# Ordering of the GpSimd tap-spreading copies against neighbouring GpSimd work in a fused group-norm and circular-convolution kernel

A Trainium2 kernel in raw Bass, reviewed for correctness before it was run.

## The reference

~~~python
import numpy as np
import jax
import jax.numpy as jnp
def _softmax(x, axis=-1):
    return jax.nn.softmax(x, axis=axis)
def _gelu(x):
    return jax.nn.gelu(x, approximate=True)
def _silu(x):
    return jax.nn.silu(x)
def _sigmoid(x):
    return jax.nn.sigmoid(x)
def _layernorm(x, axis=-1, eps=1e-5):
    m = jnp.mean(x, axis=axis, keepdims=True)
    v = jnp.var(x, axis=axis, keepdims=True)
    return (x - m) / jnp.sqrt(v + eps)
def _scatter_add(tgt, idx, src, axis=0):
    return tgt.at[idx].add(src)
def _segment_sum(src, seg, n):
    return jax.ops.segment_sum(src, seg, n)
kernel_name = 'mk_conv_preact_d1_conv_nchw384_624409'
def setup_inputs(seed: int = 0):
    np.random.seed(seed)
    _w = jnp.asarray
    def _rec_inputs():
        import jax
        import jax.numpy as jnp
        _gk = jax.random.key(seed)
        x = -0.0001476 + 0.9999 * jax.random.normal(jax.random.fold_in(_gk, 1), (32, 384, 56, 56), jnp.float32)
        return x
    x = _rec_inputs()
    def _L0_conv_setup():
        import jax, jax.numpy as jnp
        import numpy as np
        B, C, H, W = (32, 384, 56, 56)
        key = jax.random.key(seed)
        k1, k2, k3 = jax.random.split(key, 3)
        x = jax.random.normal(k1, (B, C, H, W), dtype=jnp.float32)
        weight = jax.random.normal(k2, (C, 1, H, 1), dtype=jnp.float32) * 0.02
        bias = jax.random.normal(k3, (C,), dtype=jnp.float32)
        return {'x': x, 'weight': weight, 'bias': bias}
    _L0_conv_all = _L0_conv_setup()
    _L0_conv_in = {k: v for k, v in _L0_conv_all.items() if k in ('weight', 'bias', )}
    del _L0_conv_all
    return {
        "x": x,
        "L0_conv_weight": _L0_conv_in["weight"],
        "L0_conv_bias": _L0_conv_in["bias"],
    }
def reference(x, L0_conv_weight, L0_conv_bias):
    import jax
    import jax.numpy as jnp
    def _L0_conv_ref(x, weight, bias):
        import jax, jax.numpy as jnp
        import numpy as np
        B, C, H, W = (32, 384, 56, 56)
        x_cat = jnp.concatenate([x, x[:, :, :-1, :]], axis=2)
        out = jax.lax.conv_general_dilated(x_cat, weight, window_strides=(1, 1), padding='VALID', dimension_numbers=('NCHW', 'OIHW', 'NCHW'), feature_group_count=x.shape[1])
        return out + bias[None, :, None, None]
    def _gn(v, G=32, eps=1e-5):
        B_, C_, H_, W_ = v.shape
        g = v.reshape(B_, G, C_ // G, H_, W_)
        m = jnp.mean(g, axis=(2, 3, 4), keepdims=True)
        s = jnp.var(g, axis=(2, 3, 4), keepdims=True)
        return ((g - m) / jnp.sqrt(s + eps)).reshape(v.shape)
    def _ln_c(v, eps=1e-6):
        m = jnp.mean(v, axis=1, keepdims=True)
        s = jnp.var(v, axis=1, keepdims=True)
        return (v - m) / jnp.sqrt(s + eps)
    def _ln_t(v, eps=1e-5):
        m = jnp.mean(v, axis=-1, keepdims=True)
        s = jnp.var(v, axis=-1, keepdims=True)
        return (v - m) / jnp.sqrt(s + eps)
    def _to_tokens(v):
        B_, C_, H_, W_ = v.shape
        return v.reshape(B_, C_, H_ * W_).transpose(0, 2, 1)
    def _from_tokens(t, like):
        B_, C_, H_, W_ = like.shape
        return t.transpose(0, 2, 1).reshape(B_, C_, H_, W_)
    x = x + _L0_conv_ref(_gn(x), L0_conv_weight, L0_conv_bias)
    return x
_drawn_inputs = setup_inputs
def setup_inputs(seed=0):
    import zlib
    import numpy as np
    out = dict(_drawn_inputs(seed))
    spreads = {}
    factors = {}
    for name, (base, spread) in spreads.items():
        noise = np.random.default_rng([zlib.crc32(name.encode()), seed]).standard_normal(out[name].shape)
        drawn = base * np.exp(spread * noise) if base else spread * noise
        out[name] = jnp.asarray(drawn.astype(out[name].dtype))
    for name, factor in factors.items():
        out[name] = (out[name] * factor).astype(out[name].dtype)
    return out
~~~

## The kernel before

This version failed with a data race:

~~~text
RaceCondition: Serialization hazard (Pool instruction with Q7 core 4 writing SBUF partitions 64-79 then Pool instruction with Q7 core 0 writing SBUF partitions 64-79): the earlier instruction is Pool instruction #38 and engine Pool is only synchronized with Pool instructions through #37 when the current instruction issues; two Q7 cores both reading, or both writing, the same 16 SBUF partitions at the same time can corrupt data and hang the Pool engine (seen on trn2 hardware). Make the Pool engine wait for the earlier instruction's completion before it issues the current one.
Earlier instruction:
I-775 :  PL TensorTensor wait:S[pool_link]>=29 out=[dt.float32@shift_set:[[32, 128], [1, 8]]] in=[dt.float32@nmean_set:[[32, 128], [1, 8]], dt.float32@rstd_set:[[32, 128], [1, 8]]] op=AluOpType.mult  update:S[coef_ready]++1
Current instruction:
I-778 :  PL TensorCopy wait:S[runs_zeroed]>=1 out=[dt.float32@runs_set+197376:[[3072, 32], [1, 672]]] in=[dt.float32@raw_set:[[672, 32], [1, 672]]] 
~~~

~~~python
import itertools
from contextlib import ExitStack
import concourse.bass as bass
from concourse import mybir
ALU = mybir.AluOpType
ACT = mybir.ActivationFunctionType
AXIS = mybir.AxisListType
F32 = mybir.dt.float32
B, C, H, W = 32, 384, 56, 56
GROUPS = 32
CG = C // GROUPS
EPS = 1e-5
PAR = 2
P = 128
SIDE = P // PAR
EDGE = SIDE - H
DATA = PAR * H
BP = 8
HALVES = 2
CH = CG // HALVES
ROW = CH * W
FREE = BP * ROW
N = BP * W
UNITS = GROUPS * B // (PAR * BP)
PER_GROUP = UNITS // GROUPS
COUNT = CG * H * W
SUBS = HALVES * BP * 2
BLOCK = SIDE * CG
RUN = H * CG
TAPS = PAR * BLOCK
SKIP = EDGE * CG
QUAD = 32
TURN = (H - QUAD) * CG
PER_CHUNK = P // QUAD
CHUNKS = GROUPS // PER_CHUNK
XS = 6
NS = 2
RS = 4
BANKS = 6
KEEP = 4
LEAD_STATS = 3
LEAD_COEF = 2
LEAD_NORM = 1
DVE_CH = (0, 2, 4, 6, 8, 10)
ACT_CH = (1, 3, 5, 7, 9, 11)
def through(channels, u, c):
    return u * len(channels) + sum(k <= c for k in channels)
def build(nc, x, taps, bias, out):
    with ExitStack() as ctx:
        def sb(name, shape):
            return ctx.enter_context(nc.sbuf_tensor(name, shape, F32))
        def psum(name, shape):
            return ctx.enter_context(nc.psum_tensor(name, shape, F32))
        def sem(name):
            return ctx.enter_context(nc.semaphore(name))
        xt = sb("xt", [P, XS, HALVES, FREE])
        xn = sb("xn", [P, NS, HALVES, FREE])
        kept = sb("kept", [P, KEEP, N])
        raw = sb("raw", [P, RUN])
        runs = sb("runs", [P, 2, TAPS])
        bias_all = sb("bias_all", [P, C])
        neg_mean = sb("neg_mean", [P, P])
        avg = sb("avg", [P, P])
        avg_dev = sb("avg_dev", [P, P])
        eps = sb("eps", [P, 1])
        warm = sb("warm", [P, 1])
        three_halves = sb("three_halves", [P, BP])
        st = sb("st", [P, RS, HALVES, BP, 6])
        mpart = sb("mpart", [P, BP, 2])
        msum = sb("msum", [P, RS, BP])
        nmean = sb("nmean", [P, RS, BP])
        dev = sb("dev", [P, RS, SUBS])
        var = sb("var", [P, RS, BP])
        std = sb("std", [P, RS, BP])
        r0 = sb("r0", [P, RS, BP])
        hv = sb("hv", [P, BP])
        newt = sb("newt", [P, BP])
        rstd = sb("rstd", [P, RS, BP])
        shift = sb("shift", [P, RS, BP])
        conv = [psum(f"conv{p}", [P, 512]) for p in range(BANKS)]
        p_mean = psum("p_mean", [P, 512])
        p_var = psum("p_var", [P, 512])
        x_loaded = [[sem(f"x_loaded{s}_{h}") for h in range(HALVES)] for s in range(XS)]
        out_stored = [[sem(f"out_stored{s}_{h}") for h in range(HALVES)] for s in range(XS)]
        taps_loaded = sem("taps_loaded")
        taps_spread = sem("taps_spread")
        bias_loaded = sem("bias_loaded")
        consts_set = sem("consts_set")
        runs_zeroed = sem("runs_zeroed")
        taps_laid = sem("taps_laid")
        pool_link = sem("pool_link")
        stats_ready = sem("stats_ready")
        msum_ready = sem("msum_ready")
        mean_ready = sem("mean_ready")
        nmean_ready = sem("nmean_ready")
        dev_ready = sem("dev_ready")
        pvar_ready = sem("pvar_ready")
        var_ready = sem("var_ready")
        std_ready = sem("std_ready")
        r0_ready = sem("r0_ready")
        coef_ready = sem("coef_ready")
        norm_ready = sem("norm_ready")
        conv_ready = sem("conv_ready")
        dve_taken = sem("dve_taken")
        act_evicted = sem("act_evicted")
        pool_added = sem("pool_added")
        def channel_of(tile, slot, c):
            half = tile[0:P, slot, c // CH, :].rearrange("k (b c w) -> k b c w", b=BP, c=CH)
            return half[:, :, c % CH, :]
        def bias_of(u, c):
            k = u // PER_GROUP * CG + c
            return bias_all[:, k:k + 1]
        def kept_of(u, c):
            return kept[:, (through(ACT_CH, u, c) - 1) % KEEP, :].rearrange("k (b w) -> k b w", b=BP)
        def bank(c):
            return conv[c % BANKS][:, 0:N]
        def bank_bw(c):
            return bank(c).rearrange("k (b w) -> k b w", b=BP)
        block = ctx.enter_context(nc.Block())
        @block.sync
        def _(sp):
            def load(n, h):
                if n >= UNITS:
                    return
                if n >= XS:
                    sp.wait_ge(out_stored[n % XS][h], 16 * (n // XS))
                sp.dma_start(xt[:, n % XS, h, :], x[n, :, h, :]).then_inc(x_loaded[n % XS][h], 16)
            def load_taps(j):
                if j > 0:
                    sp.wait_ge(taps_spread, PER_CHUNK * j)
                sp.dma_start(raw[:], taps[j]).then_inc(taps_loaded, 16)
            def store(u, h):
                last = (h + 1) * CH - 1
                sp.wait_ge(dve_taken, through(DVE_CH, u, last))
                sp.wait_ge(pool_added, through(ACT_CH, u, last))
                sp.dma_start(out[u, :, h, :], xt[EDGE:EDGE + DATA, u % XS, h, :]).then_inc(out_stored[u % XS][h], 16)
            for h in range(HALVES):
                load(0, h)
            for h in range(HALVES):
                load(1, h)
            load_taps(0)
            sp.dma_start(bias_all[:], bias.broadcast_to([P, C])).then_inc(bias_loaded, 16)
            for n in range(2, XS):
                for h in range(HALVES):
                    load(n, h)
            for u in range(UNITS):
                for h in range(HALVES):
                    store(u, h)
                    j = u // (PER_CHUNK * PER_GROUP) + 1
                    if h == 1 and u % (PER_CHUNK * PER_GROUP) == (PER_CHUNK - 1) * PER_GROUP and j < CHUNKS:
                        load_taps(j)
                    if u >= 1:
                        load(u - 1 + XS, h)
            for s in range(XS):
                for h in range(HALVES):
                    sp.wait_ge(out_stored[s][h], 16 * len(range(s, UNITS, XS)))
        @block.gpsimd
        def _(pool):
            link = itertools.count(1)
            def chained(ins):
                ins.then_inc(pool_link, 1)
                pool.wait_ge(pool_link, next(link))
            chained(nc.gpsimd.memset(neg_mean[:], -1.0 / (H * SUBS // BP)))
            chained(nc.gpsimd.memset(avg[:], 1.0 / COUNT))
            chained(nc.gpsimd.memset(avg_dev[:], 1.0 / (H * SUBS // BP)))
            for m in (neg_mean, avg, avg_dev):
                chained(nc.gpsimd.memset(m[:, 0:EDGE], 0.0))
                chained(nc.gpsimd.memset(m[:, EDGE + DATA:P], 0.0))
                for first in (EDGE, SIDE):
                    cols = m[:, first:first + H]
                    chained(nc.gpsimd.affine_select(out=cols, in_=cols, compare_op=ALU.is_ge, fill=0.0,
                                                    base=-first, pattern=[[0, H]], channel_multiplier=1))
                    chained(nc.gpsimd.affine_select(out=cols, in_=cols, compare_op=ALU.is_ge, fill=0.0,
                                                    base=first + H - 1, pattern=[[0, H]], channel_multiplier=-1))
            nc.gpsimd.memset(three_halves[:], 1.5).then_inc(consts_set, 1)
            pool.wait_ge(consts_set, 2)
            def add_means(n):
                r = n % RS
                pool.wait_ge(stats_ready, n + 1)
                chained(nc.gpsimd.tensor_tensor(
                    mpart[:], st[:, r, 0, :, :].rearrange("k b (e f) -> k b e f", e=2)[:, :, :, 1],
                    st[:, r, 1, :, :].rearrange("k b (e f) -> k b e f", e=2)[:, :, :, 1], ALU.add))
                nc.gpsimd.tensor_tensor(msum[:, r, :], mpart[:, :, 0], mpart[:, :, 1], ALU.add
                                        ).then_inc(msum_ready, 1)
            def deviations(n):
                r = n % RS
                pool.wait_ge(nmean_ready, n + 1)
                d = dev[:, r, :].rearrange("k (h b e) -> k h b e", h=HALVES, b=BP)
                for h in range(HALVES):
                    means = st[:, r, h, :, :].rearrange("k b (e f) -> k b e f", e=2)[:, :, :, 1]
                    nm = nmean[:, r, :].rearrange("k (b o) -> k b o", o=1).broadcast_to([P, BP, 2])
                    ins = nc.gpsimd.tensor_tensor(d[:, h], means, nm, ALU.add)
                    ins.then_inc(pool_link, 1)
                    top = next(link)
                pool.wait_ge(pool_link, top)
                nc.gpsimd.tensor_tensor(dev[:, r, :], dev[:, r, :], dev[:, r, :], ALU.mult).then_inc(dev_ready, 1)
            def newton(n):
                r = n % RS
                pool.wait_ge(var_ready, n + 1)
                chained(nc.gpsimd.tensor_scalar(hv[:], var[:, r, :], EPS, -0.5, ALU.add, ALU.mult))
                pool.wait_ge(r0_ready, n + 1)
                chained(nc.gpsimd.tensor_tensor(newt[:], r0[:, r, :], r0[:, r, :], ALU.mult))
                chained(nc.gpsimd.tensor_tensor(newt[:], newt[:], hv[:], ALU.mult))
                chained(nc.gpsimd.tensor_tensor(newt[:], newt[:], three_halves[:], ALU.add))
                chained(nc.gpsimd.tensor_tensor(rstd[:, r, :], newt[:], r0[:, r, :], ALU.mult))
                nc.gpsimd.tensor_tensor(shift[:, r, :], nmean[:, r, :], rstd[:, r, :], ALU.mult
                                        ).then_inc(coef_ready, 1)
            def spread(g):
                if g % PER_CHUNK == 0:
                    pool.wait_ge(taps_loaded, 16 * (g // PER_CHUNK + 1))
                if g >= 2:
                    pool.wait_ge(conv_ready, (g - 1) * PER_GROUP * CG)
                else:
                    pool.wait_ge(runs_zeroed, 1)
                q = g % PER_CHUNK * QUAD
                near = runs[SIDE:SIDE + QUAD, g % 2, BLOCK:BLOCK + RUN]
                far = runs[SIDE + QUAD:P, g % 2, BLOCK:BLOCK + RUN]
                nc.gpsimd.tensor_copy(near, raw[q:q + QUAD, :])
                nc.gpsimd.tensor_copy(far[:, 0:RUN - TURN], raw[q:q + QUAD, TURN:RUN])
                nc.gpsimd.tensor_copy(far[:, RUN - TURN:RUN], raw[q:q + QUAD, 0:TURN]).then_inc(taps_spread, 1)
            def add_x(u, c):
                pool.wait_ge(act_evicted, through(ACT_CH, u, c))
                cell = channel_of(xt, u % XS, c)
                nc.gpsimd.tensor_tensor(cell, cell, kept_of(u, c), ALU.add).then_inc(pool_added, 1)
            for n in range(LEAD_COEF):
                add_means(n)
                deviations(n)
                newton(n)
                spread(n)
            add_means(LEAD_COEF)
            for u in range(UNITS):
                n = u + LEAD_COEF
                add_x(u, ACT_CH[0])
                if n < UNITS:
                    deviations(n)
                for c in ACT_CH[1:4]:
                    add_x(u, c)
                if n < UNITS:
                    newton(n)
                add_x(u, ACT_CH[4])
                if n + 1 < UNITS:
                    add_means(n + 1)
                add_x(u, ACT_CH[5])
                g = u // PER_GROUP + 1
                if u % PER_GROUP == 1 and 2 <= g < GROUPS:
                    spread(g)
        @block.vector
        def _(dve):
            nc.vector.memset(eps[:], EPS).then_inc(consts_set, 1)
            nc.vector.memset(runs[:], 0.0).then_inc(runs_zeroed, 1)
            def stats(n, k0, k1):
                for k in range(k0, k1):
                    h, b = k // BP, k % BP
                    if b == 0:
                        dve.wait_ge(x_loaded[n % XS][h], 16 * (n // XS) + 16)
                    ins = nc.vector.bn_stats(st[:, n % RS, h, b, :], xt[0:P, n % XS, h, b * ROW:(b + 1) * ROW])
                if k1 == HALVES * BP:
                    ins.then_inc(stats_ready, 1)
            def lay_out(g):
                dve.wait_ge(taps_spread, g + 1)
                side = runs[SIDE:P, g % 2, BLOCK:BLOCK + RUN]
                nc.vector.tensor_copy(runs[0:SIDE, g % 2, SKIP:RUN], side[:, SKIP:RUN])
                nc.vector.tensor_copy(runs[0:SIDE, g % 2, RUN:BLOCK], side[:, 0:SKIP]).then_inc(taps_laid, 1)
            def add_vars(n):
                dve.wait_ge(pvar_ready, n + 1)
                parts = p_var[:, n % RS * SUBS:(n % RS + 1) * SUBS]
                nc.vector.tensor_reduce(var[:, n % RS, :], parts.rearrange("k (h b e) -> k b h e", h=HALVES, b=BP),
                                        AXIS.XY, ALU.add).then_inc(var_ready, 1)
            def invert(n):
                dve.wait_ge(std_ready, n + 1)
                nc.vector.reciprocal(r0[:, n % RS, :], std[:, n % RS, :]).then_inc(r0_ready, 1)
            def take(u, c):
                dve.wait_ge(conv_ready, u * CG + c + 1)
                cell = channel_of(xt, u % XS, c)
                nc.vector.scalar_tensor_tensor(out=cell, in0=bank_bw(c), scalar=bias_of(u, c), in1=cell,
                                               op0=ALU.add, op1=ALU.add).then_inc(dve_taken, 1)
            ALL = HALVES * BP
            stats(0, 0, ALL)
            stats(1, 0, ALL // 2)
            add_vars(0)
            stats(1, ALL // 2, ALL * 3 // 4)
            invert(0)
            stats(1, ALL * 3 // 4, ALL)
            lay_out(0)
            stats(2, 0, ALL // 2)
            add_vars(1)
            stats(2, ALL // 2, ALL * 3 // 4)
            invert(1)
            stats(2, ALL * 3 // 4, ALL)
            dve.wait_ge(bias_loaded, 16)
            ends = (3, 6, 8, 11, 13, 16)
            for u in range(UNITS):
                for k, c in enumerate(DVE_CH):
                    if u + LEAD_STATS < UNITS:
                        stats(u + LEAD_STATS, ends[k - 1] if k else 0, ends[k])
                    take(u, c)
                    if k == 1 and u % PER_GROUP == PER_GROUP - 1 and u + 1 < UNITS:
                        lay_out((u + 1) // PER_GROUP)
                    if u + LEAD_COEF < UNITS:
                        if k == 3:
                            add_vars(u + LEAD_COEF)
                        if k == 4:
                            invert(u + LEAD_COEF)
        @block.scalar
        def _(act):
            def negmean(n):
                act.wait_ge(mean_ready, n + 1)
                nc.scalar.copy(nmean[:, n % RS, :], p_mean[:, n % RS * BP:(n % RS + 1) * BP]
                               ).then_inc(nmean_ready, 1)
            def root(n):
                act.wait_ge(var_ready, n + 1)
                nc.scalar.activation(std[:, n % RS, :], var[:, n % RS, :], ACT.Sqrt, bias=eps[:, 0:1]
                                     ).then_inc(std_ready, 1)
            def normalize(n, b0, b1):
                if b0 == 0:
                    act.wait_ge(coef_ready, n + 1)
                    if n >= NS:
                        act.wait_ge(conv_ready, (n - NS + 1) * CG)
                for b in range(b0, b1):
                    part = slice(b * ROW, (b + 1) * ROW)
                    ins = nc.scalar.activation(xn[:, n % NS, :, part], xt[0:P, n % XS, :, part], ACT.Identity,
                                               scale=rstd[:, n % RS, b:b + 1], bias=shift[:, n % RS, b:b + 1])
                if b1 == BP:
                    ins.then_inc(norm_ready, 1)
            def evict(u, c):
                act.wait_ge(conv_ready, u * CG + c + 1)
                if through(ACT_CH, u, c) > KEEP:
                    act.wait_ge(pool_added, through(ACT_CH, u, c) - KEEP)
                nc.scalar.activation(kept_of(u, c), bank_bw(c), ACT.Identity, bias=bias_of(u, c)
                                     ).then_inc(act_evicted, 1)
            act.wait_ge(consts_set, 2)
            nc.scalar.activation(warm[:], eps[:], ACT.Sqrt)
            negmean(0)
            root(0)
            negmean(1)
            normalize(0, 0, 2)
            root(1)
            normalize(0, 2, BP)
            act.wait_ge(bias_loaded, 16)
            for u in range(UNITS):
                n, m = u + LEAD_NORM, u + LEAD_COEF
                if n < UNITS:
                    normalize(n, 0, 2)
                evict(u, ACT_CH[0])
                if m < UNITS:
                    negmean(m)
                if n < UNITS:
                    normalize(n, 2, 4)
                evict(u, ACT_CH[1])
                if n < UNITS:
                    normalize(n, 4, 5)
                evict(u, ACT_CH[2])
                if n < UNITS:
                    normalize(n, 5, 7)
                evict(u, ACT_CH[3])
                if m < UNITS:
                    root(m)
                if n < UNITS:
                    normalize(n, 7, BP)
                for c in ACT_CH[4:]:
                    evict(u, c)
        @block.tensor
        def _(pe):
            def mean(n):
                pe.wait_ge(msum_ready, n + 1)
                nc.tensor.matmul(p_mean[:, n % RS * BP:(n % RS + 1) * BP], neg_mean[:], msum[:, n % RS, :],
                                 start=True, stop=True).then_inc(mean_ready, 1)
            def variance(n):
                r = n % RS
                dst = p_var[:, r * SUBS:(r + 1) * SUBS]
                squares = st[:, r].rearrange("k h b (e f) -> k (h b e) f", e=2)[:, :, 2]
                pe.wait_ge(dev_ready, n + 1)
                nc.tensor.matmul(dst, avg[:], squares, start=True, stop=False)
                nc.tensor.matmul(dst, avg_dev[:], dev[:, r, :], start=False, stop=True).then_inc(pvar_ready, 1)
            def convolve(u, c):
                if c == 0:
                    pe.wait_ge(norm_ready, u + 1)
                    if u % PER_GROUP == 0:
                        pe.wait_ge(taps_laid, u // PER_GROUP + 1)
                before = u * CG + c - BANKS
                if before >= 0:
                    v, k = before // CG, before % CG
                    if k in DVE_CH:
                        pe.wait_ge(dve_taken, through(DVE_CH, v, k))
                    else:
                        pe.wait_ge(act_evicted, through(ACT_CH, v, k))
                lay = runs[:, u // PER_GROUP % 2, :].rearrange("k (m c) -> k m c", c=CG)
                nc.tensor.matmul(bank(c), lay[:, :, c], channel_of(xn, u % NS, c), start=True, stop=True
                                 ).then_inc(conv_ready, 1)
            pe.wait_ge(consts_set, 2)
            for n in range(LEAD_COEF):
                mean(n)
                variance(n)
            for u in range(UNITS):
                n = u + LEAD_COEF
                for c in range(CG):
                    convolve(u, c)
                    if n < UNITS:
                        if c == 2:
                            mean(n)
                        if c == 5:
                            variance(n)
def kernel(x, L0_conv_weight, L0_conv_bias):
    import numpy as np
    import concourse.bacc as bacc
    from concourse.bass_utils import run_bass_kernel_spmd
    x = np.asarray(x)
    xs = x.reshape(PER_GROUP, BP, PAR, GROUPS, HALVES, CH, H, W).transpose(3, 0, 2, 6, 4, 1, 5, 7)
    xs = np.ascontiguousarray(xs).reshape(UNITS, PAR, H, HALVES, FREE)
    padded = np.zeros((UNITS, P, HALVES, FREE), np.float32)
    padded[:, EDGE:SIDE] = np.roll(xs[:, 0], -EDGE, axis=1)
    padded[:, SIDE:SIDE + H] = xs[:, 1]
    w = np.asarray(L0_conv_weight).reshape(GROUPS, CG, H)
    lag = (np.arange(QUAD)[:, None] - np.arange(H)[None, :]) % H
    ws = np.ascontiguousarray(np.take(w, lag, axis=2).transpose(0, 2, 3, 1).reshape(CHUNKS, P, RUN))
    bs = np.ascontiguousarray(np.asarray(L0_conv_bias).reshape(1, C))
    nc = bacc.Bacc("TRN2", target_bir_lowering=False, num_devices=1)
    arrays = {"x": padded, "taps": ws, "bias": bs}
    aps = [nc.dram_tensor(k, a.shape, F32, kind="ExternalInput").ap() for k, a in arrays.items()]
    out = nc.dram_tensor("out", (UNITS, DATA, HALVES, FREE), F32, kind="ExternalOutput").ap()
    build(nc, *aps, out)
    got = run_bass_kernel_spmd(nc, [arrays], core_ids=[0]).results[0]["out"]
    got = got.reshape(UNITS, PAR, H, HALVES, FREE)
    got = np.stack([np.roll(got[:, 0], EDGE, axis=1), got[:, 1]], axis=1)
    got = got.reshape(GROUPS, PER_GROUP, PAR, H, HALVES, BP, CH, W).transpose(1, 5, 2, 0, 4, 6, 3, 7)
    return np.ascontiguousarray(got).reshape(B, C, H, W)
~~~

## The change

The kernel normalizes x by group, applies a circular convolution along H as a matmul against a banded tap matrix, and adds bias and residual. GpSimd builds each group's tap matrix by copying 32-partition slices of `raw` into the upper half of `runs`, and VectorE mirrors them into the lower half. The change orders these partition-shifting copies against every GpSimd instruction around them. The copies are chained through `pool_link`, preceded by a wait on the last coefficient or residual add, and followed by a wait on `taps_spread`, so no two Q7 cores touch the same 16 partitions at once.

~~~diff
--- before.py
+++ after.py
@@ -214,19 +214,21 @@
                     pool.wait_ge(runs_zeroed, 1)
                 q = g % PER_CHUNK * QUAD
                 near = runs[SIDE:SIDE + QUAD, g % 2, BLOCK:BLOCK + RUN]
                 far = runs[SIDE + QUAD:P, g % 2, BLOCK:BLOCK + RUN]
-                nc.gpsimd.tensor_copy(near, raw[q:q + QUAD, :])
-                nc.gpsimd.tensor_copy(far[:, 0:RUN - TURN], raw[q:q + QUAD, TURN:RUN])
+                chained(nc.gpsimd.tensor_copy(near, raw[q:q + QUAD, :]))
+                chained(nc.gpsimd.tensor_copy(far[:, 0:RUN - TURN], raw[q:q + QUAD, TURN:RUN]))
                 nc.gpsimd.tensor_copy(far[:, RUN - TURN:RUN], raw[q:q + QUAD, 0:TURN]).then_inc(taps_spread, 1)
+                pool.wait_ge(taps_spread, g + 1)
             def add_x(u, c):
                 pool.wait_ge(act_evicted, through(ACT_CH, u, c))
                 cell = channel_of(xt, u % XS, c)
                 nc.gpsimd.tensor_tensor(cell, cell, kept_of(u, c), ALU.add).then_inc(pool_added, 1)
             for n in range(LEAD_COEF):
                 add_means(n)
                 deviations(n)
                 newton(n)
+                pool.wait_ge(coef_ready, n + 1)
                 spread(n)
             add_means(LEAD_COEF)
             for u in range(UNITS):
                 n = u + LEAD_COEF
@@ -242,8 +244,9 @@
                     add_means(n + 1)
                 add_x(u, ACT_CH[5])
                 g = u // PER_GROUP + 1
                 if u % PER_GROUP == 1 and 2 <= g < GROUPS:
+                    pool.wait_ge(pool_added, through(ACT_CH, u, ACT_CH[5]))
                     spread(g)
         @block.vector
         def _(dve):
             nc.vector.memset(eps[:], EPS).then_inc(consts_set, 1)
~~~

## The check

The check is the build for the chip, then a run in the instruction-level simulator with its race detector on. The run must end, and the outputs must be finite and agree with the reference within bounds. The ways it can end:

A. it passes
B. a data race: two accesses to the same memory (SBUF, PSUM or DRAM) that nothing orders, a PSUM bank conflict among them
C. a semaphore race: a wait that different increments can meet, or an increment or clear that is not ordered with a wait and can change what the wait sees
D. deadlock or hang: instructions wait on each other for ever, whether the build finds the cycle, the simulator stops, or the run times out
E. NaN or inf turns up in an output or on the way
F. wrong values: finite, but they differ from the reference by more than the check allows
G. a read of memory that was never written or still holds another tile's data, or an access out of bounds
H. the build refuses the kernel: no space, an operand or instruction that the hardware rules do not allow, or a check of the builder such as low-precision accumulation
I. the chip stops the program with an error

## The review, before the run

**The reported hazard.** In the lead-in, `pool.wait_ge(coef_ready, n + 1)` covers the `shift` multiply, the last Pool instruction before `spread(n)`. Copies one and two go through `chained`, and copy three is covered by `pool.wait_ge(taps_spread, g + 1)`. In the main loop, `pool.wait_ge(pool_added, through(ACT_CH, u, ACT_CH[5]))` waits for 6(u+1), which the last `add_x` supplies. The unchained `msum` add precedes that `add_x` on every core, so it is covered too. `taps_spread` rises by one per spread and g runs 0, 1, 2, …, so g+1 is exact. The hazard is closed.

**Where `spread` sits against `lay_out`.** This place deserves the least trust. UNITS = 64 and PER_GROUP = 2.
- Pool calls `spread(g)` with `g = u // PER_GROUP + 1` at odd u and g ≥ 2. The first call is u = 3, g = 2, after `add_x(3, 11)`.
- VectorE calls `lay_out((u + 1) // PER_GROUP)` at odd u when `k == 1`. At u = 1 this is `lay_out(1)`, fed by the lead-in's `spread(1)`. At u = 3 it is `lay_out(2)`, right after `take(3, 2)`, and it waits for `taps_spread` ≥ 3.

The third increment needs Pool to pass `add_x(3, 11)`:
- `add_x(3, 11)` waits for `act_evicted` ≥ 24, which is `evict(3, 11)`.
- `evict(3, 11)` waits for `conv_ready` ≥ 48.
- PE issues in order, so `convolve(3, 10)` must run first. There `before` = 36 + 10 − 6 = 40, giving v = 3, k = 4. PE waits for `dve_taken` ≥ 18 + 3 = 21.
- VectorE at `lay_out(2)` has issued 18 + 2 = 20 takes. `take(3, 4)` comes after the wait it is stuck on.

The cycle is VectorE waiting on Pool, Pool on ScalarE, ScalarE on PE, and PE on VectorE. `conv_ready` stops at 46 and `taps_spread` at 2. Nothing else increments these semaphores. The added waits do not cause this: the earlier version has the same order but stopped at the first spread.

**Can anything fail before u = 3?**
- `xt`: `load` waits on `out_stored`, and `store` waits on `dve_taken` and `pool_added`. `normalize` and `bn_stats` reads are covered through `conv_ready`. Safe.
- `xn`: two slots, rewritten after `conv_ready` ≥ (n−1)·12. Safe.
- `kept`: `evict` waits for `pool_added` four back. Safe.
- `conv` banks: each is reused only after its own take or evict. Safe.
- `p_mean`: `mean(n+1)` follows `deviations(n)`, hence `negmean(n)`. No bank clash.
- `p_var`: `variance(n+1)` follows `newton(n)`, hence `add_vars(n)`. Safe.
- `st`, `dev`, `var`, `std`, `r0`, `rstd`, `shift` and `nmean`: four slots, with the old readers ordered through later stages. Safe.
- `raw`: one DMA per chunk, reloaded after `taps_spread` ≥ 4j. `runs` is zeroed before the first spread.
- Lead-in and units 0 to 2: the waits resolve. `lay_out(0)` and `lay_out(1)` have their spreads, and `variance(2)` needs only `add_x(0, 1)` before it.

**Values.** `neg_mean` and `avg_dev` use 1/224, with 224·168 = 37632 = COUNT. The turn by 24 columns in `far` matches (32+k−m) mod 56. The side-0 layout matches the rolled rows. Padding partitions normalize to zero, because the masked matrices make their mean and `shift` zero. Taps are finite there.

**Space.** SBUF is about 200 KB per partition, PSUM uses all eight banks, and the earlier version already built with the same allocations.

Chances: A 3%, B 6%, C 1%, D 87%, E 0.5%, F 1%, G 0.5%, H 0.5%, I 0.5%.

Forecast: D

## The result

The version deadlocked.

~~~text
DeadlockException: Deadlock detected!
simulate(): machine quiescent with 28 timeline(s) still parked — deadlock:
  core 0 I-3381: parked on SemWait { wait: SyncWait { sync_type: semaphore, id: 125, ant_name: Some("taps_spread"), wait_mode: sem_ge_imm, wait_value: Some(3), wait_reg: None }, receive_overhead_ns: 7 }
  core 0 I-3382: parked on DeviceAcquire { device: Engine { engine: DVE, component: WAIT_STAGE }, role: OTHER, parts: DeviceParts { mask: 65535, mode: 0 } }
  core 0 I-3383: parked on DeviceAcquire { device: Engine { engine: DVE, component: WAIT_STAGE }, role: OTHER, parts: DeviceParts { mask: 65535, mode: 0 } }
  core 0 I-3384: parked on DeviceAcquire { device: Engine { engine: DVE, component: WAIT_STAGE }, role: OTHER, parts: DeviceParts { mask: 65535, mode: 0 } }
  core 0 I-3386: parked on DeviceAcquire { device: Engine { engine: DVE, component: WAIT_STAGE }, role: OTHER, parts: DeviceParts { mask: 65535, mode: 0 } }
  core 0 I-3388: parked on DeviceAcquire { device: Engine { engine: DVE, component: WAIT_STAGE }, role: OTHER, parts: DeviceParts { mask: 65535, mode: 0 } }
  core 0 I-3389: parked on DeviceAcquire { device: Engine { engine: DVE, component: WAIT_STAGE }, role: OTHER, parts: DeviceParts { mask: 65535, mode: 0 } }
  core 0 I-3390: parked on DeviceAcquire { device: Engine { engine: DVE, component: WAIT_STAGE }, role: OTHER, parts: DeviceParts { mask: 65535, mode: 0 } }
  core 0 I-3392: parked on DeviceAcquire { device: Engine { engine: DVE, component: WAIT_STAGE }, role: OTHER, parts: DeviceParts { mask: 65535, mode: 0 } }
  core 0 I-3398: parked on DeviceAcquire { device: Engine { engine: DVE, component: ISSUE_QUEUE }, role: OTHER, parts: DeviceParts { mask: 65535, mode: 0 } }
  core 0 I-5608: parked on SemWait { wait: SyncWait { sync_type: semaphore, id: 137, ant_name: Some("var_ready"), wait_mode: sem_ge_imm, wait_value: Some(6), wait_reg: None }, receive_overhead_ns: 8 }
  core 0 I-5609: parked on DeviceAcquire { device: Engine { engine: Activation, component: WAIT_STAGE }, role: OTHER, parts: DeviceParts { mask: 65535, mode: 0 } }
  core 0 I-5611: parked on DeviceAcquire { device: Engine { engine: Activation, component: WAIT_STAGE }, role: OTHER, parts: DeviceParts { mask: 65535, mode: 0 } }
  core 0 I-7644: parked on DeviceAcquire { device: Engine { engine: PE, component: WAIT_STAGE }, role: OTHER, parts: DeviceParts { mask: 65535, mode: 0 } }
  core 0 I-7644: parked on SemWait { wait: SyncWait { sync_type: semaphore, id: 143, ant_name: Some("dve_taken"), 
~~~

## The repair

A later version passed the same check. Against the failing version:

~~~diff
--- before.py
+++ after.py
@@ -56,7 +56,7 @@
         xt = sb("xt", [P, XS, HALVES, FREE])
         xn = sb("xn", [P, NS, HALVES, FREE])
         kept = sb("kept", [P, KEEP, N])
-        raw = sb("raw", [P, RUN])
+        raw = sb("raw", [P, 2, RUN])
         runs = sb("runs", [P, 2, TAPS])
         bias_all = sb("bias_all", [P, C])
         neg_mean = sb("neg_mean", [P, P])
@@ -82,7 +82,7 @@
         p_var = psum("p_var", [P, 512])
         x_loaded = [[sem(f"x_loaded{s}_{h}") for h in range(HALVES)] for s in range(XS)]
         out_stored = [[sem(f"out_stored{s}_{h}") for h in range(HALVES)] for s in range(XS)]
-        taps_loaded = sem("taps_loaded")
+        taps_loaded = [sem(f"taps_loaded{s}") for s in range(2)]
         taps_spread = sem("taps_spread")
         bias_loaded = sem("bias_loaded")
         consts_set = sem("consts_set")
@@ -126,9 +126,9 @@
                     sp.wait_ge(out_stored[n % XS][h], 16 * (n // XS))
                 sp.dma_start(xt[:, n % XS, h, :], x[n, :, h, :]).then_inc(x_loaded[n % XS][h], 16)
             def load_taps(j):
-                if j > 0:
-                    sp.wait_ge(taps_spread, PER_CHUNK * j)
-                sp.dma_start(raw[:], taps[j]).then_inc(taps_loaded, 16)
+                if j >= 2:
+                    sp.wait_ge(taps_spread, PER_CHUNK * (j - 1))
+                sp.dma_start(raw[:, j % 2, :], taps[j]).then_inc(taps_loaded[j % 2], 16)
             def store(u, h):
                 last = (h + 1) * CH - 1
                 sp.wait_ge(dve_taken, through(DVE_CH, u, last))
@@ -143,10 +143,11 @@
             for n in range(2, XS):
                 for h in range(HALVES):
                     load(n, h)
+            load_taps(1)
             for u in range(UNITS):
                 for h in range(HALVES):
                     store(u, h)
-                    j = u // (PER_CHUNK * PER_GROUP) + 1
+                    j = u // (PER_CHUNK * PER_GROUP) + 2
                     if h == 1 and u % (PER_CHUNK * PER_GROUP) == (PER_CHUNK - 1) * PER_GROUP and j < CHUNKS:
                         load_taps(j)
                     if u >= 1:
@@ -206,8 +207,9 @@
                 nc.gpsimd.tensor_tensor(shift[:, r, :], nmean[:, r, :], rstd[:, r, :], ALU.mult
                                         ).then_inc(coef_ready, 1)
             def spread(g):
+                j = g // PER_CHUNK
                 if g % PER_CHUNK == 0:
-                    pool.wait_ge(taps_loaded, 16 * (g // PER_CHUNK + 1))
+                    pool.wait_ge(taps_loaded[j % 2], 16 * (j // 2 + 1))
                 if g >= 2:
                     pool.wait_ge(conv_ready, (g - 1) * PER_GROUP * CG)
                 else:
@@ -215,9 +217,9 @@
                 q = g % PER_CHUNK * QUAD
                 near = runs[SIDE:SIDE + QUAD, g % 2, BLOCK:BLOCK + RUN]
                 far = runs[SIDE + QUAD:P, g % 2, BLOCK:BLOCK + RUN]
-                chained(nc.gpsimd.tensor_copy(near, raw[q:q + QUAD, :]))
-                chained(nc.gpsimd.tensor_copy(far[:, 0:RUN - TURN], raw[q:q + QUAD, TURN:RUN]))
-                nc.gpsimd.tensor_copy(far[:, RUN - TURN:RUN], raw[q:q + QUAD, 0:TURN]).then_inc(taps_spread, 1)
+                chained(nc.gpsimd.tensor_copy(near, raw[q:q + QUAD, j % 2, :]))
+                chained(nc.gpsimd.tensor_copy(far[:, 0:RUN - TURN], raw[q:q + QUAD, j % 2, TURN:RUN]))
+                nc.gpsimd.tensor_copy(far[:, RUN - TURN:RUN], raw[q:q + QUAD, j % 2, 0:TURN]).then_inc(taps_spread, 1)
                 pool.wait_ge(taps_spread, g + 1)
             def add_x(u, c):
                 pool.wait_ge(act_evicted, through(ACT_CH, u, c))
@@ -244,7 +246,7 @@
                     add_means(n + 1)
                 add_x(u, ACT_CH[5])
                 g = u // PER_GROUP + 1
-                if u % PER_GROUP == 1 and 2 <= g < GROUPS:
+                if u % PER_GROUP == 0 and 2 <= g < GROUPS:
                     pool.wait_ge(pool_added, through(ACT_CH, u, ACT_CH[5]))
                     spread(g)
         @block.vector
~~~

## Which parts matter

Each of these was run through the same check:

- only the part of the repair at lines 59 to 59 (from `raw = sb("raw", [P, RUN])`) of the failing version: was refused by the build ("AssertionError: in_.size() = 86016, out.size() = 172032 in_.shape = (128, 672), out.shape = (128, 2, 672) /   line 424, in kernel: build(nc, *aps, out) /   line 120, in build: @block.sync")
- only the part of the repair at lines 129 to 146 (from `if j > 0:`) of the failing version: was refused by the build ("IndexError: too many indices for AP: access pattern is 2-dimensional, but 3 were indexed /   line 425, in kernel: build(nc, *aps, out) /   line 120, in build: @block.sync")
- the repair without its part at lines 59 to 59 (from `raw = sb("raw", [P, RUN])`) of the failing version: was refused by the build ("IndexError: too many indices for AP: access pattern is 2-dimensional, but 3 were indexed /   line 426, in kernel: build(nc, *aps, out) /   line 120, in build: @block.sync")
- the repair without its part at lines 129 to 146 (from `if j > 0:`) of the failing version: was refused by the build ("AssertionError: in_.size() = 86016, out.size() = 172032 in_.shape = (128, 672), out.shape = (128, 2, 672) /   line 425, in kernel: build(nc, *aps, out) /   line 120, in build: @block.sync")
- the repair without its part at lines 149 to 149 (from `j = u // (PER_CHUNK * PER_GROUP) + 1`) of the failing version: failed with a data race ("RaceCondition: Single-core race (core 0) / WRITE(raw) without proper synchronization with prior op READ(raw) which is Pool instruction #183, but this WRITE is only synchronized with Pool instructions through #182. The current op is SDMA packets on HWDGE queue of SP (qSPDynamicHW) engines 0,1,2,3,4,5,6,7,8,9,10,11,12,13,14,15 (#40 on engine 0). / Prior Instruction I-1076 :  PL TensorCopy wait:S[conv_ready]>=72 out=[dt.float32@runs_set+197376:[[3072, 32], [1, 672]]] in=[dt.float32@raw_set+672:[[1344, 32], [1, 672]]]  update:S[pool_link]++1")
- the repair without its part at lines 218 to 247 (from `chained(nc.gpsimd.tensor_copy(near, raw[q:q + QUAD, :]))`) of the failing version: was refused by the build ("AssertionError: tensor_copy free size mismatch: AP[0] has 672 elements per partition, AP[1] has 1344 elements per partition /   line 426, in kernel: build(nc, *aps, out) /   line 158, in build: @block.gpsimd")

## Why

**Where the waiter stands.** PER_GROUP is 2. In unit u = 3, VectorE's code order is `take(3, 0)`, `take(3, 2)`, `lay_out(2)`, then at `k == 3` `add_vars(5)`, and at `k == 4` `invert(5)`. `lay_out(2)` opens with `dve.wait_ge(taps_spread, g + 1)`, which asks for 3. This is the printed VectorE entry: `taps_spread`, `wait_value: Some(3)`.

**Where the holder stands.** The third increment of `taps_spread` comes from `spread(2)` on Pool. The condition `if u % PER_GROUP == 1 and 2 <= g < GROUPS:` places that call at the end of the same unit u = 3. Earlier in that unit Pool must run `newton(5)`, which starts with `pool.wait_ge(var_ready, n + 1)`, a wait for 6. The sixth `var_ready` comes from `add_vars(5)`, which VectorE reaches only after `lay_out(2)`. VectorE therefore waits for Pool, and Pool waits for VectorE.

**The other parked engines fit.**
- ScalarE in u = 3 runs `evict(3, 7)` and then `root(5)`, which waits for `var_ready` ≥ 6, as printed. By then `act_evicted` is 18 + 4 = 22, enough for Pool to finish `add_x(3, 7)` and reach `newton(5)`.
- PE at `convolve(3, 10)` has `before` = 40, so it needs `dve_taken` ≥ 21. VectorE has issued 18 + 2 = 20 takes. The print names `dve_taken` but its value is cut off, and the part shown has no Pool entry, so Pool's place is read from the code.

A second, longer cycle lies behind the first. `add_x(3, 11)` needs `evict(3, 11)`, which needs PE past `convolve(3, 10)`, which needs `take(3, 4)`.

**What the change did.** The added chains and waits remove the Pool hazard but do not create the cycle. The order of `spread` and `lay_out` was already there. The earlier version stopped at `spread(0)`: its copy waits on `runs_zeroed` and writes slot 0 of `runs`, so it never reached u = 3.

**What the repair does.** The line that removes the cycle is `if u % PER_GROUP == 0 and 2 <= g < GROUPS:`. It puts `spread(2)` at the end of u = 2, and in general one unit ahead of the matching `lay_out`. Everything Pool needs from VectorE up to that point is VectorE's work in u ≤ 2, the latest being `add_vars(4)`, `invert(4)`, the end of `stats(5)` and takes of that unit. The `runs` slot is still protected by `pool.wait_ge(conv_ready, (g - 1) * PER_GROUP * CG)`. This is a cure, since the producer now comes before the consumer in an order that can be met.

The remaining lines double-buffer `raw`, split `taps_loaded` and load tap chunks one step earlier. Five of the six partial runs were refused for shape or index mismatches, because the `raw` edits must go together; those five say nothing about the deadlock. The sixth kept `+ 1` in the chunk index. It raced a DMA write of `raw` against a copy with `wait:S[conv_ready]>=72`, which is `spread(4)` since (4 − 1)·24 = 72. So that run, which has the moved `spread`, got past `taps_spread` = 3. Its race belongs to the new buffer: chunk 1 is loaded a second time, with no wait on `taps_spread`.

**Not settled.** No run tried the condition alone. By the code, with one `raw` buffer, `load_taps(1)` follows `store(6, 1)`, whose waits do not depend on `spread(4)` in u = 6. The one-line change therefore looks sufficient, not run. The second `raw` buffer would then only take that load off the path to `spread`; this is an inference.

## On a chip

This would hang a chip too: the waits in the code form a closed circle and nothing outside `spread` and `add_vars` increments `taps_spread` or `var_ready`. The Trainium skill's "Debugging Trainium Hangs" lists an unsatisfiable set of semaphore waits as a cause of kernel-level hangs, seen there as an execution timeout. No run on a chip is shown.

## The review in hindsight

The review was right in letter, semaphore, wait value and unit. The deciding step was setting `lay_out(2)` after `take(3, 2)` on VectorE against `spread(2)` at the end of the same unit on Pool, then asking what Pool needs first.

It has one real flaw. "The third increment needs Pool to pass `add_x(3, 11)`" is true, but Pool stops before that. Code order puts `newton(n)` ahead of `add_x(u, ACT_CH[4])`, and `newton(5)` waits for `var_ready` ≥ 6, which `add_vars(5)` supplies at `k == 3`, after `lay_out(2)` at `k == 1`. That is a two-engine cycle.

The same omission misplaced ScalarE. The review's chain has it held at `evict(3, 11)` on `conv_ready`, while the print has it on `var_ready` 6, which is `root(5)`. The longer cycle it gave is genuine in the code, and its count of 46 for `conv_ready` agrees with PE stopping at `convolve(3, 10)`.

## What to carry to other kernels

When one engine lays out data that another prepares, write both programs for the same trip in order. Then check that nothing the producer waits for before its increment is issued after the consumer's wait. Once a race that stopped a run early is fixed, trace the later trips afresh, because the earlier run never tested them. When adding a second buffer, move the load index as well as the waits: the run that kept the old index raced.
